# Run-time skipping of empty expert tiles on the compute engines, in both passes of the expert phase

A Trainium2 kernel in raw Bass for eight cores, reviewed for correctness before it was run.

## The reference

~~~python
import numpy as np
import jax
import jax.numpy as jnp
def _softmax(x, axis=-1):
    return jax.nn.softmax(x, axis=axis)
def _gelu(x):
    return jax.nn.gelu(x, approximate=True)
def _silu(x):
    return jax.nn.silu(x)
def _sigmoid(x):
    return jax.nn.sigmoid(x)
def _layernorm(x, axis=-1, eps=1e-5):
    m = jnp.mean(x, axis=axis, keepdims=True)
    v = jnp.var(x, axis=axis, keepdims=True)
    return (x - m) / jnp.sqrt(v + eps)
def _scatter_add(tgt, idx, src, axis=0):
    return tgt.at[idx].add(src)
def _segment_sum(src, seg, n):
    return jax.ops.segment_sum(src, seg, n)
kernel_name = 'mk_seq_postln_d1_jaxref_1024_1dc81e'
def setup_inputs(seed: int = 0):
    np.random.seed(seed)
    _w = jnp.asarray
    def _L0_attn_setup():
        import jax, jax.numpy as jnp
        import numpy as np
        N_HEADS = 16
        CHUNK = 128
        def _phi(x):
            return jax.nn.elu(x) + 1.0
        key = jax.random.key(seed)
        ks = jax.random.split(key, 5)
        d = 1024
        scale = (2.0 / (d + d)) ** 0.5
        W = lambda k: jax.random.normal(k, (d, d), jnp.float32) * scale
        return {'x': jax.random.normal(ks[0], (4, 4096, d), jnp.float32), 'Wq': W(ks[1]), 'bq': jnp.zeros((d,), jnp.float32), 'Wk': W(ks[2]), 'bk': jnp.zeros((d,), jnp.float32), 'Wv': W(ks[3]), 'bv': jnp.zeros((d,), jnp.float32), 'Wo': W(ks[4]), 'bo': jnp.zeros((d,), jnp.float32)}
    _L0_attn_in = _L0_attn_setup()
    def _L0_ffn_setup():
        import jax, jax.numpy as jnp
        import numpy as np
        TOP_K = 2
        key = jax.random.key(seed)
        k1, k2, k3 = jax.random.split(key, 3)
        B, S, H, E = (4, 2048, 1024, 8)
        x = jax.random.normal(k1, (B, S, H), dtype=jnp.float32)
        gate_w = jax.random.normal(k2, (E, H), dtype=jnp.float32) / np.sqrt(H)
        gate_b = jnp.zeros((E,), dtype=jnp.float32)
        expert_w = jax.random.normal(k3, (E, H, H), dtype=jnp.float32) / np.sqrt(H)
        expert_b = jnp.zeros((E, H), dtype=jnp.float32)
        return {'x': x, 'gate_w': gate_w, 'gate_b': gate_b, 'expert_w': expert_w, 'expert_b': expert_b}
    _L0_ffn_in = _L0_ffn_setup()
    _d = {
        "L0_attn_x": _L0_attn_in["x"],
        "L0_attn_Wq": _L0_attn_in["Wq"],
        "L0_attn_bq": _L0_attn_in["bq"],
        "L0_attn_Wk": _L0_attn_in["Wk"],
        "L0_attn_bk": _L0_attn_in["bk"],
        "L0_attn_Wv": _L0_attn_in["Wv"],
        "L0_attn_bv": _L0_attn_in["bv"],
        "L0_attn_Wo": _L0_attn_in["Wo"],
        "L0_attn_bo": _L0_attn_in["bo"],
        "L0_ffn_gate_w": _L0_ffn_in["gate_w"],
        "L0_ffn_gate_b": _L0_ffn_in["gate_b"],
        "L0_ffn_expert_w": _L0_ffn_in["expert_w"],
        "L0_ffn_expert_b": _L0_ffn_in["expert_b"],
    }
    _x0 = _d["L0_attn_x"]
    _d["L0_attn_x"] = jax.random.normal(jax.random.fold_in(jax.random.key(seed), 1), (8, 4096, 1024), dtype=_x0.dtype)
    del _x0
    return _d
def reference(L0_attn_x, L0_attn_Wq, L0_attn_bq, L0_attn_Wk, L0_attn_bk, L0_attn_Wv, L0_attn_bv, L0_attn_Wo, L0_attn_bo, L0_ffn_gate_w, L0_ffn_gate_b, L0_ffn_expert_w, L0_ffn_expert_b):
    def _L0_attn_ref(x, Wq, bq, Wk, bk, Wv, bv, Wo, bo):
        import jax, jax.numpy as jnp
        import numpy as np
        N_HEADS = 16
        CHUNK = 128
        def _phi(x):
            return jax.nn.elu(x) + 1.0
        b, s, dm = x.shape
        h = N_HEADS
        d = dm // h
        def proj(W, bias):
            y = x @ W.T + bias
            return y.reshape(b, s, h, d).transpose(0, 2, 1, 3).reshape(b * h, s, d)
        q = _phi(proj(Wq, bq))
        k = _phi(proj(Wk, bk))
        v = proj(Wv, bv)
        C = CHUNK
        n = s // C
        to_chunks = lambda t: t.reshape(b * h, n, C, d).transpose(1, 0, 2, 3)
        qc, kc, vc = (to_chunks(q), to_chunks(k), to_chunks(v))
        mask = jnp.tril(jnp.ones((C, C), bool))
        def step(carry, inp):
            S, z = carry
            qi, ki, vi = inp
            scores = jnp.einsum('bqd,bkd->bqk', qi, ki)
            scores = jnp.where(mask, scores, jnp.zeros((), scores.dtype))
            num = jnp.einsum('bqk,bkd->bqd', scores, vi) + jnp.einsum('bqd,bde->bqe', qi, S)
            kcum = jnp.cumsum(ki, axis=1) + z[:, None, :]
            den = jnp.sum(qi * kcum, axis=-1, keepdims=True)
            out = num / den
            S2 = S + jnp.einsum('bkd,bke->bde', ki, vi)
            z2 = z + ki.sum(axis=1)
            return ((S2, z2), out)
        init = (jnp.zeros((b * h, d, d), x.dtype), jnp.zeros((b * h, d), x.dtype))
        _, outs = jax.lax.scan(step, init, (qc, kc, vc))
        out = outs.transpose(1, 0, 2, 3).reshape(b, h, s, d).transpose(0, 2, 1, 3).reshape(b, s, dm)
        return out @ Wo.T + bo
    def _L0_ffn_ref(x, gate_w, gate_b, expert_w, expert_b):
        import jax, jax.numpy as jnp
        import numpy as np
        TOP_K = 2
        gates = jax.nn.softmax(jnp.einsum('bsh,eh->bse', x, gate_w) + gate_b, axis=-1)
        top_gates, top_idx = jax.lax.top_k(gates, TOP_K)
        expert_out = jnp.einsum('bsh,eoh->bseo', x, expert_w) + expert_b
        selected = jnp.take_along_axis(expert_out, top_idx[..., None], axis=2)
        return (selected * top_gates[..., None]).sum(axis=2)
    x = L0_attn_x
    x = _layernorm(x + _L0_attn_ref(x, L0_attn_Wq, L0_attn_bq, L0_attn_Wk, L0_attn_bk, L0_attn_Wv, L0_attn_bv, L0_attn_Wo, L0_attn_bo), axis=-1)
    x = _layernorm(x + _L0_ffn_ref(x, L0_ffn_gate_w, L0_ffn_gate_b, L0_ffn_expert_w, L0_ffn_expert_b), axis=-1)
    return x
~~~

## The kernel before

This version passed the check below.

Parts that the change does not touch are left out, as marked.

~~~python
import numpy as np
from contextlib import ExitStack
import concourse.bass as bass
import concourse.mybir as mybir
from concourse.bass_utils import run_bass_kernel_spmd
F32 = mybir.dt.float32
BF16 = mybir.dt.bfloat16
I32 = mybir.dt.int32
U32 = mybir.dt.uint32
AF = mybir.ActivationFunctionType
ALU = mybir.AluOpType
AX = mybir.AxisListType
S = 4096
DM = 1024
NE = 8
KB = 8
NCH = 32
NSC = 8
CAP = 4096
NROW = NE * CAP + 128
NT = 39
NDYN = 31
FW = 1048
F_TOK, F_POS, F_GATE = 1040, 1041, 1043
BW = 1040
OOB = 1 << 20
EPS = 1e-5
W_AT = 16512
ORDER = [0, 1, 2, 4, 5, 6, 3, 7]
C_TRI, C_IOTA, C_B16, C_B32, C_P, C_T1 = 0, 128, 144, 160, 176, 177
C_BQ, C_BK, C_BV, C_GB, C_GW, C_TOK = 178, 186, 194, 202, 210, 274
C_N = 306
class Streams:
    def __init__(self, nc, es):
        self.nc = nc
        self.es = es
        self.q = {k: [] for k in ("PE", "DVE", "ACT", "POOL", "SP")}
        self.sem = {}
        self.seen = {k: {} for k in self.q}
    def _sem(self, name):
        if name not in self.sem:
            self.sem[name] = [self.es.enter_context(self.nc.semaphore(name)), 0]
        return self.sem[name]
    def wait(self, eng, *toks):
        for tok in toks:
            if tok is None or tok[1] <= 0:
                continue
            name, val = tok
            if self.seen[eng].get(name, 0) >= val:
                continue
            self.seen[eng][name] = val
            h = self._sem(name)[0]
            self.q[eng].append(lambda e, h=h, v=val: e.wait_ge(h, v))
    def op(self, eng, fn, inc=None, k=1):
        if inc is None:
            self.q[eng].append(fn)
            return None
        s = self._sem(inc)
        s[1] += k
        h = s[0]
        self.q[eng].append(lambda e, fn=fn, h=h, k=k: fn(e).then_inc(h, k))
        return (inc, s[1])
    def last(self, name):
        return (name, self._sem(name)[1])
def build():
    nc = bass.Bass("TRN2", target_bir_lowering=False)
    ext = lambda n, sh, d=F32: nc.dram_tensor(n, sh, d, kind="ExternalInput").ap()
    dx = ext("x", [S, DM])
    dxt = ext("xt", [NSC, 128, KB, 512])
    dw = [ext(n, [128, KB, DM]) for n in ("wq", "wk", "wv", "wo")]
    dew = ext("ew", [NE, 128, KB, DM])
    deb = ext("eb", [NE, DM])
    dbo = ext("bo", [128, DM])
    dcb = ext("cb", [128, C_N])
    dcc = ext("cc", [128, 256])
    dout = nc.dram_tensor("out", [S, DM], F32, kind="ExternalOutput").ap()
    drm = lambda n, sh, d: nc.dram_tensor(n, sh, d, kind="Internal").ap()
    escr = drm("escr", [NE, 128, KB * DM], BF16)
    xs = drm("xs", [NROW, BW], BF16)
    xfd = drm("xfd", [NROW, FW], F32)
    y2d = drm("y2d", [S, DM], F32)
    es = ExitStack()
    sb = lambda n, sh, d: es.enter_context(nc.sbuf_tensor(n, sh, d))
    W = [sb(f"W{k}", [128, 8 * DM], BF16) for k in range(KB)]
    wcol = lambda m, k, c0, n: W[k][:, m * DM + c0: m * DM + c0 + n]
    xt = [[wcol(4, k, j * 512, 512) for k in range(KB)] for j in range(2)]
    qt = [[wcol(5, f, j * 512, 512) for f in range(KB)] for j in range(2)]
    kt = [[wcol(6, f, j * 512, 512) for f in range(KB)] for j in range(2)]
    msc = [[wcol(7, 2 * j + hf, 0, 1024) for hf in range(2)] for j in range(2)]
    attn = [wcol(7, 4 + j, 0, 1024) for j in range(2)]
    attnT = [wcol(7, 6 + j, 0, 1024) for j in range(2)]
    AR = sb("AR", [128, 18120], F32)
    ar_at = [0]
    def area(n, d=F32):
        per = 1 if d == F32 else 2
        lo = ar_at[0] * per
        ar_at[0] += n // per
        return (AR[:] if d == F32 else AR[:].bitcast(d))[:, lo:lo + n]
    vext_t = area(8320, BF16)
    vext = lambda j, c: vext_t[:, j * 4160 + c * 1040: j * 4160 + (c + 1) * 1040]
# ... lines 101 to 111 left out
    NXT, NXF, NY = 6, 8, 4
    xTb = [area(1024, BF16) for j in range(NXT)]
    XF = [area(FW) for j in range(NXF)]
    Y = [area(1024) for j in range(NY)]
    xb = [area(1040, BF16) for j in range(2)]
    R = [XF[6 + j // 2].bitcast(BF16)[:, j % 2 * BW:(j % 2 + 1) * BW] for j in range(4)] + xb
    assert ar_end == 18120 and ar_at[0] <= ar_end - FW
    S_f = sb("S_f", [128, 520], F32)
    cb = sb("cbs", [128, C_N], F32)
    id_b = sb("id_b", [128, 128], BF16)
# ... lines 122 to 124 left out
    eb16 = sb("eb16", [48, 512], BF16)
    tok_i = sb("tok_i", [128, 32], I32)
    acc16 = [sb(f"acc16{j}", [128, 16], BF16) for j in range(2)]
    lnst = [sb(f"lnst{j}", [128, 12], F32) for j in range(3)]
    mnv = [sb(f"mnv{j}", [128, 2], F32) for j in range(3)]
    rstd = [sb(f"rstd{j}", [128, 1], F32) for j in range(3)]
    nmr = [sb(f"nmr{j}", [128, 1], F32) for j in range(3)]
    epst = sb("epst", [128, 1], F32)
    first_exp = sb("first_exp", [128, 1], F32)
    nht = sb("nht", [128, 1], F32)
    rden = [sb(f"rden{j}", [128, 16], F32) for j in range(2)]
    lg = [sb(f"lg{j}", [128, 8], F32) for j in range(2)]
    ngm = [sb(f"ngm{j}", [128, 1], F32) for j in range(2)]
    eg = [sb(f"eg{j}", [128, 8], F32) for j in range(2)]
    sg = [sb(f"sg{j}", [128, 1], F32) for j in range(2)]
    rg = [sb(f"rg{j}", [128, 1], F32) for j in range(2)]
    t8 = [sb(f"t8{j}", [128, 8], F32) for j in range(2)]
    ix8 = [sb(f"ix8{j}", [128, 8], U32) for j in range(2)]
    ixf = [sb(f"ixf{j}", [128, 2], F32) for j in range(2)]
    oh = [sb(f"oh{j}", [128, 16], BF16) for j in range(2)]
    pr = [sb(f"pr{j}", [128, 16], F32) for j in range(2)]
    wT = [sb(f"wT{j}", [48, 128], BF16) for j in range(2)]
    st16 = lambda i: S_f[:, i * 16:(i + 1) * 16]
    st16i = lambda i: S_f[:].bitcast(I32)[:, i * 16:(i + 1) * 16]
    nf, cum, le, len_, pp, pidx = [st16(i) for i in range(6)]
    ni, nx, up, pad_i = [st16i(i) for i in range(6, 10)]
    ecol, scol = S_f[:, 160:162], S_f[:, 162:164]
    tab = S_f[:].bitcast(I32)[:, 164:168]
    PS = es.enter_context(nc.psum_tensor("PS", [128, 4096], F32))
    PSB = PS[:].bitcast(BF16)
    bank = lambda b, n=512: PS[:, b * 512: b * 512 + n]
    bankb = lambda b: PSB[:, b * 1024:(b + 1) * 1024]
    Q = Streams(nc, es)
    bfree = {b: [] for b in range(8)}
    ring = [0]
    def take():
        b = 4 + ring[0] % 4
        ring[0] += 1
        Q.wait("PE", *bfree[b])
        return b
    def dma(eng, sem, out, in_):
        return Q.op(eng, lambda e: e.dma_start(out, in_), inc=sem, k=16)
    limits = {}
    def limit(e, n):
        if n not in limits:
            r = e.alloc_register(f"limit{n}")
            e.reg_mov(r, n)
            limits[n] = r
        return limits[n]
    def scatter(sem, out, idx, in_, last):
        return Q.op("POOL", lambda e: e.indirect_dma_start(
            out=out, out_offset=bass.IndirectOffsetOnAxis(ap=idx, axis=0),
            in_=in_, in_offset=None, bounds_check=limit(e, last), oob_is_err=False),
            inc=sem, k=16)
    def gather(sem, out, in_, idx, last):
        return Q.op("POOL", lambda e: e.indirect_dma_start(
            out=out, out_offset=None, in_=in_,
            in_offset=bass.IndirectOffsetOnAxis(ap=idx, axis=0),
            bounds_check=limit(e, last), oob_is_err=False), inc=sem, k=16)
    v_cb = dma("SP", "dcb", cb[:], dcb)
    dma("POOL", "dcc", id_b[:], dcc[:, 0:128])
    v_cc = dma("POOL", "dcc", stri_b[:], dcc[:, 128:256])
# ... lines 187 to 190 left out
    xt_tok = {0: None}
    Q.wait("SP", first[5])
    v_bo = dma("SP", "dbo", cbc, dbo)
    def load_xt(s, free):
        Q.wait("POOL", *free)
# ... lines 196 to 204 left out
    for r in range(4):
        v_eb = dma("POOL", "deb", eb16[r // 2 * 32 + r % 2 * 8:r // 2 * 32 + r % 2 * 8 + 8, :],
                   deb[:, r // 2 * 512:(r // 2 + 1) * 512])
    v_eps = Q.op("DVE", lambda e: e.memset(epst[:], EPS), inc="cdv")
    Q.wait("ACT", v_eps)
    Q.op("ACT", lambda e: e.activation(first_exp[:], epst[:], AF.Exp), inc="cac")
    Q.op("DVE", lambda e: e.memset(vext_t, 1.0), inc="cdv")
    Q.op("DVE", lambda e: e.memset(S_f[:], 0.0), inc="cdv")
    Q.op("DVE", lambda e: e.memset(S_b[0], 0.0), inc="cdv")
    Q.op("DVE", lambda e: e.memset(S_b[1], 0.0), inc="cdv")
    Q.op("DVE", lambda e: e.memset(ones_b[:], 1.0), inc="cdv")
    Q.op("DVE", lambda e: e.memset(nht[:], -0.5), inc="cdv")
    def make_pad(tile):
        v0 = Q.op("DVE", lambda e: e.memset(tile, 0.0), inc="cdv")
        Q.wait("DVE", v0)
        Q.op("DVE", lambda e: e.memset(tile.bitcast(I32)[:, 512:513], OOB), inc="cdv")
        return Q.op("DVE", lambda e: e.memset(
            tile.bitcast(I32)[:, F_TOK:F_TOK + 1], OOB), inc="cdv")
    v_pad = make_pad(padt)
    for j in range(3):
# ... lines 225 to 240 left out
    def init_rows(e_i, after):
        r = slice(e_i * CAP, e_i * CAP + 128)
        Q.wait("SP", v_pad, after)
        dma("SP", "dini", xs[r, :], zb0)
        ini_tok[0] = dma("SP", "dini", xfd[r, :], padt)
        xf_free[3] = [ini_tok[0]]
    qt_tok = [[None] * KB, [None] * KB]
# ... lines 248 to 255 left out
    def unit_mm(s, u, b, k):
# ... lines 257 to 261 left out
        else:
            c, hh = (u - 16) // 2, u % 2
            lt = xt[j][k][:, c * 128:(c + 1) * 128]
            rh = wcol(2, k, hh * 512, 512)
        return Q.op("PE", lambda e: e.matmul(bank(b), lt, rh, start=(k == 0),
                                             stop=(k == KB - 1)),
                    inc="cpe" if k == KB - 1 else None)
    def unit_out(s, u, b, vpe):
        j = s % 2
        unit_done[(s, u)] = vpe
        if u < 16:
# ... lines 273 to 279 left out
            Q.wait("ACT", vpe, et_free[i])
            Q.op("ACT", lambda e: e.activation(e1, bank(b), AF.Exp, bias=bc), inc="cac")
            va = Q.op("ACT", lambda e: e.activation(e2, bank(b), AF.Relu, bias=bc),
                      inc="cac")
            bfree[b] = [va]
            Q.wait("DVE", va, *(qt_free, kt_free)[m][j])
            vd = Q.op("DVE", lambda e: e.scalar_tensor_tensor(
                dst, e1, 1.0, e2, ALU.min, ALU.add), inc="cdv")
            et_free[i] = vd
            (qt_tok, kt_tok)[m][j][f] = vd
        else:
            c, hh = (u - 16) // 2, u % 2
            dst = vext(j, c)[:, hh * 520:(hh + 1) * 520].rearrange(
                "p (h w) -> p h w", w=65)[:, :, 0:64]
            Q.wait("ACT", vpe, *v_free[j][c])
            va = Q.op("ACT", lambda e: e.activation(
                dst, bank(b).rearrange("p (h w) -> p h w", w=64), AF.Copy), inc="cac")
            bfree[b] = [va]
            v_tok[j][c][hh] = va
    def unit(s, u):
        b = take()
# ... lines 301 to 348 left out
    def preset_x0(g):
        Q.wait("SP", *(et_free if own(g) else [x0_free[g % 2]]), c_tok[0])
        x0_set[g] = dma("SP", f"dc{g % 2 + 2 * own(g)}", x0b(g), cbc)
    def add_x0(g):
        Q.wait("POOL", x0_set[g])
        x0_add[g] = Q.op("POOL", lambda e: e.dma_start(
            x0b(g), dx[g * 128:(g + 1) * 128, :], accum_op=ALU.add),
            inc=f"dx{g % 2 + 2 * own(g)}", k=16)
    def stage_kt(g):
# ... lines 358 to 395 left out
    def stage_numden(g):
# ... lines 397 to 427 left out
        vr = Q.op("DVE", lambda e: e.reciprocal(
            rden[j][:].rearrange("p (b h w) -> p b h w", h=4, w=1),
            num[:, :, :, 64:65]), inc="cdv")
        Q.wait("DVE", vr, attn_free[j])
        vd = Q.op("DVE", lambda e: e.tensor_tensor(
            attn[j].rearrange("p (b h w) -> p b h w", h=4, w=64),
# ... lines 434 to 484 left out
    def stage_oproj(g):
# ... lines 486 to 488 left out
        for hh in range(2):
# ... lines 490 to 501 left out
            bfree[b] = [vr]
            Q.wait("DVE", vr)
            vb = Q.op("DVE", lambda e, sl=sl, hh=hh: e.bn_stats(
                lnst[y][:, hh * 6:(hh + 1) * 6], xf[x][:, sl]), inc="cdv")
            x0_free[j] = vr
        attnT_free[j] = vpe
        Q.wait("DVE", vb)
        va = Q.op("DVE", lambda e: e.bn_aggr(mnv[y][:], lnst[y][:]), inc="cdv")
        Q.wait("POOL", va)
        ve = Q.op("POOL", lambda e: e.tensor_tensor(
            rstd[y][:], mnv[y][:, 1:2], epst[:], ALU.add), inc="cpl")
        Q.wait("POOL", ve)
        vp = Q.op("POOL", lambda e: e.tensor_tensor(
            rstd[y][:], rstd[y][:], nht[:], ALU.pow), inc="cpl")
# ... lines 516 to 567 left out
    def stage_top2(g):
# ... lines 569 to 571 left out
        vt = Q.op("DVE", lambda e: e.max(t8[j][:], eg[j][:]), inc="cdv")
        Q.wait("DVE", vr, vt)
        vi = Q.op("DVE", lambda e: e.max_index(ix8[j][:], t8[j][:], eg[j][:]), inc="cdv")
        vg = Q.op("DVE", lambda e: e.tensor_scalar(
# ... lines 576 to 584 left out
        oh_tok[g] = vo
        Q.wait("DVE", vo)
        fac_tok[g] = Q.op("DVE", lambda e: e.tensor_tensor(
            xf[x][:, 1024:1040].rearrange("p (l e) -> p l e", e=8),
# ... lines 589 to 591 left out
    def stage_rank(g):
# ... lines 593 to 600 left out
        acc_tok[1 - j] = Q.op("DVE", lambda e: e.tensor_tensor(
            acc16[1 - j][:], acc16[j][:], oh[j][:], ALU.add), inc="cdv")
        acc_free[j] = vpe
        Q.wait("DVE", vpe, meta_tok[g])
        vp = Q.op("DVE", lambda e: e.tensor_tensor(
            pr[j][:], bank(b, 16), oh[j][:], ALU.mult), inc="cdv")
        bfree[b] = [vp]
        oh_free[j] = [vpe]
        Q.wait("DVE", vp)
        vq = Q.op("DVE", lambda e: e.tensor_reduce(
            ixf[j][:], pr[j][:].rearrange("p (l e) -> p l e", e=8), AX.X, ALU.add),
            inc="cdv")
        Q.wait("DVE", vq)
        pos_tok[g] = Q.op("DVE", lambda e: e.tensor_copy(
            xf[x].bitcast(I32)[:, F_POS:F_POS + 2], ixf[j][:]), inc="cdv")
    def stage_meta(g):
        x, z = g % 4, g % 3
        Q.wait("POOL", *xf_free[x])
        Q.op("POOL", lambda e: e.tensor_copy(
            xf[x].bitcast(I32)[:, F_TOK:F_TOK + 1], tok_i[:, g:g + 1]), inc="cpl")
        Q.wait("POOL", *x1b_free[z])
        meta_tok[g] = Q.op("POOL", lambda e: e.tensor_copy(
            x1b[z].bitcast(I32)[:, 512:513], tok_i[:, g:g + 1]), inc="cpl")
    def stage_scatter(g):
        x, z = g % 4, g % 3
        xi = xf[x].bitcast(I32)
        Q.wait("POOL", ini_tok[0], pos_tok[g], x1b_tok[g], meta_tok[g])
        v1 = scatter(f"dsb{z}", xs, xi[:, F_POS + 1:F_POS + 2], x1b[z], NE * CAP - 1)
        Q.wait("POOL", ln_tok[g], fac_tok[g])
        v2 = scatter(f"dsf{x}", xfd, xi[:, F_POS:F_POS + 1], xf[x], NE * CAP - 1)
        x1b_free[z] = x1b_free[z] + [v1]
        xf_free[x] = [v1, v2]
    acc_free = [None, None]
    cast_n = [0]
    def cast_expert(n):
        for _ in range(n):
            i = cast_n[0]
            if i >= NE * KB:
                return
            cast_n[0] += 1
            e_i, k = i // KB, i % KB
            dma("POOL", "des", escr[e_i, :, k * 1024:(k + 1) * 1024], dew[e_i, :, k, :])
    c_tok = [None]
    def make_c():
        Q.wait("PE", v_bvb, wo_tok)
        Q.wait("DVE", v_bo)
        vd = None
        for hh in range(2):
            b = take()
            for k in range(KB):
                vpe = Q.op("PE", lambda e, b=b, k=k, hh=hh: e.matmul(
                    bank(b), x1b[0][:, k * 128:(k + 1) * 128],
                    wcol(3, k, hh * 512, 512),
                    start=(k == 0), stop=(k == KB - 1)),
                    inc="cpe" if k == KB - 1 else None)
            sl = slice(hh * 512, (hh + 1) * 512)
            Q.wait("DVE", vpe)
            vd = Q.op("DVE", lambda e, b=b, sl=sl: e.tensor_tensor(
                cbc[:, sl], bank(b), cbc[:, sl], ALU.add), inc="cdv")
            bfree[b] = [vd]
        x1b_free[0] = [vpe]
        c_tok[0] = vd
    def units_of(g):
        s, c = g // 4, g % 4
        out = [(s, 18 + 2 * c), (s, 19 + 2 * c)] if c < 3 else []
        if s + 1 < NSC:
            out += ([(s + 1, 4 * c + i) for i in range(4)] if s else
                    [(s + 1, 8 + 2 * c + i) for i in range(2)])
            if c == 3:
                out += [(s + 1, 16), (s + 1, 17)]
        return out
    w_tok = {}
    def load_w(e_i, c0=0, n=DM):
        for k in range(KB):
            w_tok[e_i] = dma("SP", f"dw{e_i}", wcol(e_i, k, c0, n),
                             escr[e_i, :, k * DM + c0:k * DM + c0 + n])
    def load_experts(g):
        if g == NCH - 6:
            Q.wait("SP", Q.last("des"), unit_done[(NSC - 1, 7)])
            load_w(0)
        if g == NCH - 5:
            Q.wait("SP", unit_done[(NSC - 1, 15)], Q.last("cpe"))
            load_w(1)
        if g == NCH - 4:
            for e_i in (4, 5, 6):
                load_w(e_i, 0, 512)
        if g == NCH - 2:
            Q.wait("SP", unit_done[(NSC - 1, 23)])
            load_w(2)
            load_w(4, 512, 512)
        if g == NCH:
            Q.wait("SP", attnT_free[(NCH - 1) % 2])
            load_w(3)
        if g == NCH - 1:
            Q.wait("SP", sb_free[NCH % 2])
            for e_i in (5, 6):
                load_w(e_i, 512, 512)
    for g in range(NCH + 3):
# ... lines 699 to 701 left out
        def nxt():
            for su in units:
                unit(*su)
                return
        late = g >= NCH - 4
        if on(1) and g >= NCH:
# ... lines 708 to 768 left out
    vt = Q.op("PE", lambda e: e.matmul(bank(b, 16), ones_b[:], acc16[NCH % 2][:],
                                       start=True, stop=True), inc="cpe")
    def dve(fn, *toks):
        Q.wait("DVE", *toks)
        return Q.op("DVE", fn, inc="cdv")
    Q.wait("DVE", *sb_tok[NCH - 2])
    P1 = cb[:, C_P:C_P + 1]
    B16 = cb[:, C_B16:C_B16 + 16]
    v3 = lambda t_: t_.rearrange("p (l e) -> p l e", e=8)
    v = dve(lambda e: e.tensor_tensor(nf, bank(b, 16), B16, ALU.subtract), vt)
    bfree[b] = [v]
    v_nf = v
    v = dve(lambda e: e.tensor_scalar(ni, nf, 1.0, -1.0, ALU.max, op1=ALU.add), v)
    v = dve(lambda e: e.tensor_scalar(nx, ni, 7, None, ALU.arith_shift_right), v)
    v_nx = v
    v = dve(lambda e: e.tensor_copy(v3(cum)[:, :, 0:1], v3(nx)[:, :, 0:1]), v)
    for i in range(1, 8):
        v = dve(lambda e, i=i: e.tensor_tensor(
            v3(cum)[:, :, i:i + 1], v3(cum)[:, :, i - 1:i], v3(nx)[:, :, i:i + 1],
            ALU.add), v)
    v = dve(lambda e: e.tensor_scalar(le, cum, P1, None, ALU.is_le), v)
    v1 = dve(lambda e: e.tensor_reduce(ecol, v3(le), AX.X, ALU.add), v)
    v = dve(lambda e: e.tensor_tensor(len_, le, nx, ALU.mult), v)
    v = dve(lambda e: e.tensor_reduce(scol, v3(len_), AX.X, ALU.add), v)
    v = dve(lambda e: e.tensor_scalar(
        scol, scol, -128.0, cb[:, C_T1:C_T1 + 1], ALU.mult, op1=ALU.add), v)
    v = dve(lambda e: e.scalar_tensor_tensor(
        scol, ecol, float(CAP), scol, ALU.mult, ALU.add), v, v1)
    dve(lambda e: e.tensor_scalar(tab[:, 0:2], scol, float(NE * CAP), None, ALU.min), v)
    v_tab = dve(lambda e: e.tensor_scalar(
        tab[:, 2:4], ecol, 7.0, float(DM), ALU.min, op1=ALU.mult), v1)
    v = dve(lambda e: e.tensor_scalar(up, nf, 127.0, None, ALU.add), v_nf)
    v = dve(lambda e: e.tensor_scalar(
        up, up, 7, 7, ALU.arith_shift_right, op1=ALU.logical_shift_left), v)
    v1 = dve(lambda e: e.tensor_scalar(pp, nf, P1, None, ALU.add), v_nf)
    v = dve(lambda e: e.tensor_tensor(pidx, pp, up, ALU.is_ge), v, v1)
    v1 = dve(lambda e: e.tensor_tensor(pp, pp, B16, ALU.add), v)
    v = dve(lambda e: e.scalar_tensor_tensor(
        pidx, nf, 128.0, pidx, ALU.is_lt, ALU.add), v)
    v_pi = dve(lambda e: e.scalar_tensor_tensor(
        pad_i, pidx, float(OOB), pp, ALU.mult, ALU.add), v, v1)
    Q.wait("DVE", *xf_free[0])
    v_pad = make_pad(xf[0])
    Q.wait("POOL", v_pi, v_pad)
    zb = xf[0].bitcast(BF16)[:, 0:BW]
    for e_i in range(NE):
        v_padn = scatter("dpn", xs, pad_i[:, 8 + e_i:9 + e_i], zb, NE * CAP - 1)
    tk = [ix8[j][:].bitcast(I32)[:, i:i + 1] for j in range(2) for i in range(3)]
    for name in ("dsb0", "dsb1", "dsb2", "dini"):
        Q.wait("SP", Q.last(name))
    fA = [Q.last(n) for n in ("dsf0", "dsf1", "dsf2", "dsf3", "cac", "cdv", "cpl")]
    xT_free = [[] for _ in range(NXT)]
    pair_free = {i: bfree[2 * i] + bfree[2 * i + 1] for i in range(4)}
    names = [0]
    def value(e, ap, top):
        names[0] += 1
        r = e.alloc_register(f"v{names[0]}")
        e.reg_load(r, ap)
        return e.snap(r, donate=True, min_val=0, max_val=top)
    def drop(e, exprs):
        vals = e.get_value_cache()
        for x in exprs:
            e.free_register(vals.lookup(x).val)
    def at_row(e, t, col, width, size, fn, start=0):
        if t < 8:
            r = ORDER[t] * CAP
            return fn(slice(r, r + 128))
        v = value(e, tab[t - 8:t - 7, col:col + 1], NE * CAP)
        ins = fn(bass.ds(v, 128))
        x = v * width + start if start else v * width
        drop(e, [x * size, x] + ([v * width] if start else []) + [v])
        return ins
    ring_of = lambda t, lst: (t if lst else t + NT) % NXT
    xT_tok = {}
    def expert_mm(t, lst, pi):
        i = ring_of(t, lst)
        Q.wait("PE", *pair_free[pi])
        Q.wait("PE", xT_tok[(t, lst)])
        if lst == 1:
            if t < 8:
                Q.wait("PE", w_tok[ORDER[t]])
        else:
            Q.wait("PE", wT_tok[t])
        if t >= 8:
            Q.wait("PE", v_tab)
        def run(e):
            v = None
            if t >= 8:
                v = value(e, tab[t - 8:t - 7, 2 + lst:3 + lst], 7 * DM)
            mm = None
            for hh in range(0 if lst else 2):
                rows = slice(hh * 32, hh * 32 + 16)
                e.matmul(bank(2 * pi + hh), wT[t % 2][rows, :], eb16[rows, :],
                         start=True, stop=False)
            for c in range(16):
                k, hh = c // 2, c % 2
                w = (wcol(ORDER[t], k, hh * 512, 512) if t < 8 else
                     W[k][:, bass.ds(v + hh * 512 if hh else v, 512)])
                mm = e.matmul(bank(2 * pi + hh), xTb[i][:, k * 128:(k + 1) * 128], w,
                              start=(lst == 1 and k == 0), stop=(k == KB - 1))
                if t >= 8:
                    x = v + 512 if hh else v
                    drop(e, [x * 2 + (W_AT + k * 16384)])
            if t >= 8:
                drop(e, [(v + 512) * 2, v + 512, v * 2, v])
            return mm
        vpe = Q.op("PE", run, inc="cpe")
        xT_free[i] = [vpe]
        return vpe
    y2_tok = [None] * NY
    tk_tok, tk_free = {}, [[] for _ in tk]
    r_tok, r_free = {}, [[] for _ in R]
    dsf = [Q.last(n) for n in ("dsf0", "dsf1", "dsf2", "dsf3")]
    turned = lambda t: t < 8 or t % 2 == 0
    tb, nturn = [bfree[6], bfree[7]], [0]
    def load_second(t):
        i, n = ring_of(t, 1), t % len(R)
        if t >= 8:
            Q.wait("SP", v_tab, v_padn)
        if turned(t):
            Q.wait("SP", *r_free[n], *(dsf if n > 3 else []))
            r_tok[t] = Q.op("SP", lambda e: at_row(
                e, t, 1, BW, 2, lambda rows: e.dma_start(R[n], xs[rows, :])),
                inc=f"dr{n}", k=16)
            return
        Q.wait("SP", *xT_free[i])
        xT_tok[(t, 1)] = Q.op("SP", lambda e: at_row(
            e, t, 1, BW, 2, lambda rows: e.dma_start_transpose(
                xTb[i].rearrange("p (k m) -> p k m", m=128), xs[rows, 0:1024])),
            inc=f"dT{i}", k=16)
        Q.wait("SP", *tk_free[n])
        tk_tok[t] = Q.op("SP", lambda e: at_row(
            e, t, 1, BW // 2, 4, lambda rows: e.dma_start(
                tk[n], xs.bitcast(I32)[rows, 512:513],
                allow_slow_non_contiguous=True), 512), inc=f"dtk{n}", k=16)
    def turn_second(t):
        i, n, b = ring_of(t, 1), t % len(R), nturn[0] % 2
        nturn[0] += 1
        Q.wait("PE", r_tok[t], *tb[b])
        for k in range(KB):
            vpe = Q.op("PE", lambda e, k=k: e.transpose(
                bankb(6 + b)[:, k * 128:(k + 1) * 128], R[n][:, k * 128:(k + 1) * 128], Id),
                inc="cpe" if k == KB - 1 else None)
        r_free[n] = [vpe]
        Q.wait("DVE", vpe, *xT_free[i])
        xT_tok[(t, 1)] = Q.op("DVE", lambda e: e.tensor_copy(xTb[i], bankb(6 + b)),
                              inc="cdv")
        tb[b] = [xT_tok[(t, 1)]]
    xf_tok, xf_out = {}, [None] * NXF
    def load_first(t):
        i = t % NXF
        Q.wait("SP", *fA, xf_out[i])
        if i >= 6:
            for j in range(4):
                Q.wait("SP", *r_free[j])
        if t >= 8:
            Q.wait("SP", v_tab, v_padf)
        xf_tok[t] = Q.op("SP", lambda e: at_row(
            e, t, 0, FW, 4, lambda rows: e.dma_start(XF[i], xfd[rows, :])),
            inc=f"df{i}", k=16)
    AHEAD, AHEADF = 5, 6
    Q.wait("SP", attnT_free[(NCH - 1) % 2], pos_tok[NCH - 1])
    for t in range(AHEAD):
        load_second(t)
    load_w(7)
    for name in ("dsf0", "dsf1", "dsf2", "dsf3"):
        Q.wait("ACT", Q.last(name))
    Q.wait("ACT", Q.last("cpe"), Q.last("cpl"), Q.last("cdv"))
    turn_second(0)
    for t in range(NT):
        pi, i, n = t % 3, t % NY, t % len(R)
        if t + AHEAD < NT:
            load_second(t + AHEAD)
        if t >= 12 and t % 4 == 0 and (t - 12) // 4 < AHEADF:
            load_first((t - 12) // 4)
        if t + 1 < NT and turned(t + 1):
            turn_second(t + 1)
        vpe = expert_mm(t, 1, pi)
        Q.wait("ACT", vpe, y2_tok[i])
        va = Q.op("ACT", lambda e, pi=pi, i=i: e.activation(
            Y[i], PS[:, pi * 1024:(pi + 1) * 1024], AF.Copy), inc="cac")
        pair_free[pi] = [va]
        Q.wait("POOL", va, r_tok[t] if turned(t) else tk_tok[t])
        idx = R[n].bitcast(I32)[:, 512:513] if turned(t) else tk[n]
        y2_tok[i] = scatter(f"dy{i}", y2d, idx, Y[i], S - 1)
        (r_free if turned(t) else tk_free)[n].append(y2_tok[i])
        if t >= 10 and t % 3 == 1 and (t - 10) // 3 < NE:
            e_i = (t - 10) // 3
            v_padf = scatter("dpf", xfd, pad_i[:, e_i:e_i + 1], xf[0], NE * CAP - 1)
    g_tok, g_free = {}, [None] * NY
    Q.wait("POOL", *y2_tok)
    xb_tok, xb_free = {}, [r_free[4], r_free[5]]
    wT_tok = {}
    tb_free = tb[0] + tb[1]
    def gather_y2(t):
        i = t % NY
        Q.wait("POOL", xf_tok[t], g_free[i])
        g_tok[t] = gather(f"dg{i}", Y[i], y2d,
                          XF[t % NXF].bitcast(I32)[:, F_TOK:F_TOK + 1], S - 1)
    def cast_first(t):
        j = t % 2
        Q.wait("ACT", xf_tok[t], *xb_free[j])
        xb_tok[t] = Q.op("ACT", lambda e: e.activation(
            xb[j], XF[t % NXF][:, 0:1040], AF.Copy), inc="cac")
    def turn_first(t):
        nonlocal tb_free
        j, i = t % 2, ring_of(t, 0)
        Q.wait("PE", xb_tok[t], *tb_free)
        for r in (0, 32):
            Q.op("PE", lambda e, r=r: e.transpose(
# ... lines 979 to 984 left out
        Q.wait("ACT", vpe, *xT_free[i])
        xT_tok[(t, 0)] = Q.op("ACT", lambda e: e.activation(
            xTb[i], bankb(6), AF.Copy), inc="cac")
        Q.wait("DVE", vpe, *xT_free[ring_of(t - 2, 0)])
        wT_tok[t] = Q.op("DVE", lambda e: e.tensor_copy(
            wT[j][:], bankb(7)[0:48, 0:128]), inc="cdv")
        tb_free = [xT_tok[(t, 0)], wT_tok[t]]
    def put_out(t, vo):
        i = t % NXF
        Q.wait("POOL", vo)
        xf_out[i] = scatter(f"do{i}", dout, XF[i].bitcast(I32)[:, F_TOK:F_TOK + 1],
                            XF[i][:, 0:1024], S - 1)
    st_free = [None] * 3
    Q.wait("PE", v_eb)
    for t in range(2):
        gather_y2(t)
    cast_first(0)
    cast_first(1)
    turn_first(0)
    vn = {}
    for t in range(NT + 2):
        if t + 2 < NT:
            gather_y2(t + 2)
        if t + 1 < NT:
            turn_first(t + 1)
        if t + 2 < NT:
            cast_first(t + 2)
        if t > 1:
            x, val = (t - 2) % 3, XF[(t - 2) % NXF][:, 0:1024]
            Q.wait("ACT", vn[t - 2])
            vo = Q.op("ACT", lambda e, x=x, val=val: e.activation(
                val, val, AF.Identity, bias=nmr[x][:, 0:1], scale=rstd[x][:, 0:1]),
                inc="cac")
            st_free[x] = vo
            put_out(t - 2, vo)
        if t + AHEADF < NT:
            load_first(t + AHEADF)
        if t >= NT:
            continue
        pi, i, j, x = t % 3, t % NXF, t % NY, t % 3
        val = XF[i][:, 0:1024]
        vpe = expert_mm(t, 0, pi)
        Q.wait("DVE", g_tok[t], xf_tok[t], xb_tok[t])
        v1 = Q.op("DVE", lambda e, i=i, j=j, val=val: e.scalar_tensor_tensor(
            val, Y[j], XF[i][:, F_GATE + 1:F_GATE + 2], val, ALU.mult, ALU.add), inc="cdv")
        g_free[j] = v1
        Q.wait("DVE", vpe, v1)
        v2 = Q.op("DVE", lambda e, i=i, pi=pi, val=val: e.scalar_tensor_tensor(
            val, PS[:, pi * 1024:(pi + 1) * 1024], XF[i][:, F_GATE:F_GATE + 1], val,
            ALU.mult, ALU.add), inc="cdv")
        pair_free[pi] = [v2]
        Q.wait("DVE", v2, st_free[x])
        for hh in range(2):
            vb = Q.op("DVE", lambda e, i=i, x=x, hh=hh: e.bn_stats(
                lnst[x][:, hh * 6:(hh + 1) * 6], XF[i][:, hh * 512:(hh + 1) * 512]),
                inc="cdv")
        Q.wait("DVE", vb)
        va = Q.op("DVE", lambda e, x=x: e.bn_aggr(mnv[x][:], lnst[x][:]), inc="cdv")
        Q.wait("POOL", va, st_free[x])
        ve = Q.op("POOL", lambda e, x=x: e.tensor_tensor(
            rstd[x][:], mnv[x][:, 1:2], epst[:], ALU.add), inc="cpl")
        Q.wait("POOL", ve)
        vr = Q.op("POOL", lambda e, x=x: e.tensor_tensor(
            rstd[x][:], rstd[x][:], nht[:], ALU.pow), inc="cpl")
        Q.wait("POOL", vr)
        vn[t] = Q.op("POOL", lambda e, x=x: e.tensor_scalar(
            nmr[x][:], mnv[x][:, 0:1], rstd[x][:, 0:1], -1.0, ALU.mult, op1=ALU.mult),
            inc="cpl")
    for i in range(NXF):
        Q.wait("POOL", Q.last(f"do{i}"))
    with nc.Block() as block:
        @block.tensor
        def _(eng):
            for f in Q.q["PE"]:
                f(eng)
        @block.vector
        def _(eng):
            for f in Q.q["DVE"]:
                f(eng)
        @block.scalar
        def _(eng):
            for f in Q.q["ACT"]:
                f(eng)
        @block.gpsimd
        def _(eng):
            for f in Q.q["POOL"]:
                f(eng)
        @block.sync
        def _(eng):
            for f in Q.q["SP"]:
                f(eng)
    es.close()
    return nc
def _prep_shared(inputs):
    f = np.float32
    a = lambda n: np.asarray(inputs[n], f)
    blk = lambda w: np.ascontiguousarray(w.T.reshape(KB, 128, DM).transpose(1, 0, 2))
    ew = a("L0_ffn_expert_w")
    cb = np.zeros((128, C_N), f)
    p = np.arange(128)
    cb[:, C_TRI:C_TRI + 128] = np.triu(np.ones((128, 128)))
    cb[:, C_IOTA:C_IOTA + 16] = np.tile(np.arange(8), 2)
    cb[:, C_B16:C_B16 + 16] = np.tile(np.arange(8) * CAP, 2)
    cb[:, C_B32:C_B32 + 16] = np.tile(np.arange(8) * (CAP // 128), 2)
    cb[:, C_P] = p
    cb[:, C_T1] = 128 * (p + 1)
    cb[:, C_BQ:C_BQ + 8] = a("L0_attn_bq").reshape(KB, 128).T
    cb[:, C_BK:C_BK + 8] = a("L0_attn_bk").reshape(KB, 128).T
    cb[:, C_BV:C_BV + 8] = a("L0_attn_bv").reshape(KB, 128).T
    cb[:, C_GB:C_GB + 8] = a("L0_ffn_gate_b")[None, :]
    cb[:, C_GW:C_GW + 64] = a("L0_ffn_gate_w").T.reshape(KB, 128, NE).transpose(
        1, 0, 2).reshape(128, 64)
    cb[:, C_TOK:C_TOK + 32] = np.arange(S).reshape(32, 128).T
    return {
        "wq": blk(a("L0_attn_Wq")), "wk": blk(a("L0_attn_Wk")),
        "wv": blk(a("L0_attn_Wv")), "wo": blk(a("L0_attn_Wo")),
# ... lines 1101 to 1107 left out
def kernel(**inputs):
# ... lines 1109 to 1112 left out
    for i in range(8):
        m = dict(sh)
        m["x"] = np.ascontiguousarray(x[i])
        m["xt"] = np.ascontiguousarray(
            x[i].T.reshape(KB, 128, NSC, 512).transpose(2, 1, 0, 3))
        in_maps.append(m)
    res = run_bass_kernel_spmd(nc, in_maps, core_ids=list(range(8)))
    return np.stack([res.results[i]["out"] for i in range(8)], axis=0)
~~~

## The change

Each routing list fills between 32 and 39 tiles of 128 tokens, but the kernel always computes all 39. The change writes the true tile count of each list to `ntile`, loads it into a register on PE, DVE, ACT and POOL, and wraps the work of tiles 32 to 38 in an `If_lt`/`Else`. An engine that skips a tile waits for its own earlier increments and then adds the increments the tile would have made, so every token value fixed at build time stays valid. Loads, gathers and scatters still run for every tile, and empty tiles carry out-of-range row indices that drop their writes.

~~~diff
--- before.py
+++ after.py
@@ -1,6 +1,7 @@
 import numpy as np
-from contextlib import ExitStack
+from contextlib import ExitStack, contextmanager
+from itertools import groupby
 import concourse.bass as bass
 import concourse.mybir as mybir
 from concourse.bass_utils import run_bass_kernel_spmd
 F32 = mybir.dt.float32
@@ -36,12 +37,24 @@
         self.es = es
         self.q = {k: [] for k in ("PE", "DVE", "ACT", "POOL", "SP")}
         self.sem = {}
         self.seen = {k: {} for k in self.q}
+        self.cond = {}
+        self.count = {}
     def _sem(self, name):
         if name not in self.sem:
             self.sem[name] = [self.es.enter_context(self.nc.semaphore(name)), 0]
         return self.sem[name]
+    @contextmanager
+    def tile(self, lst, t, engines=("PE", "DVE", "ACT")):
+        if t < S // 128:
+            yield
+            return
+        outer = {k: dict(self.seen[k]) for k in engines}
+        self.cond = {k: (lst, t) for k in engines}
+        yield
+        self.cond = {}
+        self.seen.update(outer)
     def wait(self, eng, *toks):
         for tok in toks:
             if tok is None or tok[1] <= 0:
                 continue
@@ -49,20 +62,42 @@
             if self.seen[eng].get(name, 0) >= val:
                 continue
             self.seen[eng][name] = val
             h = self._sem(name)[0]
-            self.q[eng].append(lambda e, h=h, v=val: e.wait_ge(h, v))
+            self.q[eng].append((self.cond.get(eng), lambda e, h=h, v=val: e.wait_ge(h, v), None))
     def op(self, eng, fn, inc=None, k=1):
         if inc is None:
-            self.q[eng].append(fn)
+            self.q[eng].append((self.cond.get(eng), fn, None))
             return None
         s = self._sem(inc)
+        h, was = s
         s[1] += k
-        h = s[0]
-        self.q[eng].append(lambda e, fn=fn, h=h, k=k: fn(e).then_inc(h, k))
+        self.q[eng].append((self.cond.get(eng), lambda e, fn=fn, h=h, k=k: fn(e).then_inc(h, k),
+                            (h, was, k)))
         return (inc, s[1])
     def last(self, name):
         return (name, self._sem(name)[1])
+    def count_tiles(self, eng, lst, ap):
+        def load(e):
+            r = e.alloc_register(f"count{lst}")
+            e.reg_load(r, ap)
+            self.count[(eng, lst)] = r
+        self.op(eng, load)
+    def emit(self, eng, e):
+        for cond, group in groupby(self.q[eng], key=lambda x: x[0]):
+            group = list(group)
+            if cond is None:
+                for _, fn, _ in group:
+                    fn(e)
+                continue
+            with e.If_lt(self.count[(eng, cond[0])], cond[1] + 1):
+                for h, incs in groupby([x[2] for x in group if x[2]], key=lambda x: x[0]):
+                    incs = list(incs)
+                    e.wait_ge(h, incs[0][1])
+                    e.sem_inc(h, sum(x[2] for x in incs))
+            with e.Else():
+                for _, fn, _ in group:
+                    fn(e)
 def build():
     nc = bass.Bass("TRN2", target_bir_lowering=False)
     ext = lambda n, sh, d=F32: nc.dram_tensor(n, sh, d, kind="ExternalInput").ap()
     dx = ext("x", [S, DM])
@@ -149,8 +184,9 @@
     nf, cum, le, len_, pp, pidx = [st16(i) for i in range(6)]
     ni, nx, up, pad_i = [st16i(i) for i in range(6, 10)]
     ecol, scol = S_f[:, 160:162], S_f[:, 162:164]
     tab = S_f[:].bitcast(I32)[:, 164:168]
+    ntile = S_f[:].bitcast(I32)[:, 168:170]
     PS = es.enter_context(nc.psum_tensor("PS", [128, 4096], F32))
     PSB = PS[:].bitcast(BF16)
     bank = lambda b, n=512: PS[:, b * 512: b * 512 + n]
     bankb = lambda b: PSB[:, b * 1024:(b + 1) * 1024]
@@ -794,8 +830,10 @@
         scol, scol, -128.0, cb[:, C_T1:C_T1 + 1], ALU.mult, op1=ALU.add), v)
     v = dve(lambda e: e.scalar_tensor_tensor(
         scol, ecol, float(CAP), scol, ALU.mult, ALU.add), v, v1)
     dve(lambda e: e.tensor_scalar(tab[:, 0:2], scol, float(NE * CAP), None, ALU.min), v)
+    dve(lambda e: e.tensor_scalar(
+        ntile, v3(cum)[:, :, 7:8].rearrange("p l e -> p (l e)"), 8.0, None, ALU.add), v1)
     v_tab = dve(lambda e: e.tensor_scalar(
         tab[:, 2:4], ecol, 7.0, float(DM), ALU.min, op1=ALU.mult), v1)
     v = dve(lambda e: e.tensor_scalar(up, nf, 127.0, None, ALU.add), v_nf)
     v = dve(lambda e: e.tensor_scalar(
@@ -816,8 +854,12 @@
     tk = [ix8[j][:].bitcast(I32)[:, i:i + 1] for j in range(2) for i in range(3)]
     for name in ("dsb0", "dsb1", "dsb2", "dini"):
         Q.wait("SP", Q.last(name))
     fA = [Q.last(n) for n in ("dsf0", "dsf1", "dsf2", "dsf3", "cac", "cdv", "cpl")]
+    for eng in ("PE", "DVE", "ACT", "POOL"):
+        Q.wait(eng, v_tab)
+        for lst in range(2):
+            Q.count_tiles(eng, lst, ntile[0:1, lst:lst + 1])
     xT_free = [[] for _ in range(NXT)]
     pair_free = {i: bfree[2 * i] + bfree[2 * i + 1] for i in range(4)}
     names = [0]
     def value(e, ap, top):
@@ -941,18 +983,20 @@
             load_second(t + AHEAD)
         if t >= 12 and t % 4 == 0 and (t - 12) // 4 < AHEADF:
             load_first((t - 12) // 4)
         if t + 1 < NT and turned(t + 1):
-            turn_second(t + 1)
-        vpe = expert_mm(t, 1, pi)
-        Q.wait("ACT", vpe, y2_tok[i])
-        va = Q.op("ACT", lambda e, pi=pi, i=i: e.activation(
-            Y[i], PS[:, pi * 1024:(pi + 1) * 1024], AF.Copy), inc="cac")
-        pair_free[pi] = [va]
-        Q.wait("POOL", va, r_tok[t] if turned(t) else tk_tok[t])
-        idx = R[n].bitcast(I32)[:, 512:513] if turned(t) else tk[n]
-        y2_tok[i] = scatter(f"dy{i}", y2d, idx, Y[i], S - 1)
-        (r_free if turned(t) else tk_free)[n].append(y2_tok[i])
+            with Q.tile(1, t + 1):
+                turn_second(t + 1)
+        with Q.tile(1, t):
+            vpe = expert_mm(t, 1, pi)
+            Q.wait("ACT", vpe, y2_tok[i])
+            va = Q.op("ACT", lambda e, pi=pi, i=i: e.activation(
+                Y[i], PS[:, pi * 1024:(pi + 1) * 1024], AF.Copy), inc="cac")
+            pair_free[pi] = [va]
+            Q.wait("POOL", va, r_tok[t] if turned(t) else tk_tok[t])
+            idx = R[n].bitcast(I32)[:, 512:513] if turned(t) else tk[n]
+            y2_tok[i] = scatter(f"dy{i}", y2d, idx, Y[i], S - 1)
+            (r_free if turned(t) else tk_free)[n].append(y2_tok[i])
         if t >= 10 and t % 3 == 1 and (t - 10) // 3 < NE:
             e_i = (t - 10) // 3
             v_padf = scatter("dpf", xfd, pad_i[:, e_i:e_i + 1], xf[0], NE * CAP - 1)
     g_tok, g_free = {}, [None] * NY
@@ -1005,75 +1049,75 @@
     for t in range(NT + 2):
         if t + 2 < NT:
             gather_y2(t + 2)
         if t + 1 < NT:
-            turn_first(t + 1)
+            with Q.tile(0, t + 1):
+                turn_first(t + 1)
         if t + 2 < NT:
-            cast_first(t + 2)
+            with Q.tile(0, t + 2):
+                cast_first(t + 2)
         if t > 1:
-            x, val = (t - 2) % 3, XF[(t - 2) % NXF][:, 0:1024]
-            Q.wait("ACT", vn[t - 2])
-            vo = Q.op("ACT", lambda e, x=x, val=val: e.activation(
-                val, val, AF.Identity, bias=nmr[x][:, 0:1], scale=rstd[x][:, 0:1]),
-                inc="cac")
-            st_free[x] = vo
-            put_out(t - 2, vo)
+            with Q.tile(0, t - 2):
+                x, val = (t - 2) % 3, XF[(t - 2) % NXF][:, 0:1024]
+                Q.wait("ACT", vn[t - 2])
+                vo = Q.op("ACT", lambda e, x=x, val=val: e.activation(
+                    val, val, AF.Identity, bias=nmr[x][:, 0:1], scale=rstd[x][:, 0:1]),
+                    inc="cac")
+                st_free[x] = vo
+                put_out(t - 2, vo)
         if t + AHEADF < NT:
             load_first(t + AHEADF)
         if t >= NT:
             continue
-        pi, i, j, x = t % 3, t % NXF, t % NY, t % 3
-        val = XF[i][:, 0:1024]
-        vpe = expert_mm(t, 0, pi)
-        Q.wait("DVE", g_tok[t], xf_tok[t], xb_tok[t])
-        v1 = Q.op("DVE", lambda e, i=i, j=j, val=val: e.scalar_tensor_tensor(
-            val, Y[j], XF[i][:, F_GATE + 1:F_GATE + 2], val, ALU.mult, ALU.add), inc="cdv")
-        g_free[j] = v1
-        Q.wait("DVE", vpe, v1)
-        v2 = Q.op("DVE", lambda e, i=i, pi=pi, val=val: e.scalar_tensor_tensor(
-            val, PS[:, pi * 1024:(pi + 1) * 1024], XF[i][:, F_GATE:F_GATE + 1], val,
-            ALU.mult, ALU.add), inc="cdv")
-        pair_free[pi] = [v2]
-        Q.wait("DVE", v2, st_free[x])
-        for hh in range(2):
-            vb = Q.op("DVE", lambda e, i=i, x=x, hh=hh: e.bn_stats(
-                lnst[x][:, hh * 6:(hh + 1) * 6], XF[i][:, hh * 512:(hh + 1) * 512]),
-                inc="cdv")
-        Q.wait("DVE", vb)
-        va = Q.op("DVE", lambda e, x=x: e.bn_aggr(mnv[x][:], lnst[x][:]), inc="cdv")
-        Q.wait("POOL", va, st_free[x])
-        ve = Q.op("POOL", lambda e, x=x: e.tensor_tensor(
-            rstd[x][:], mnv[x][:, 1:2], epst[:], ALU.add), inc="cpl")
-        Q.wait("POOL", ve)
-        vr = Q.op("POOL", lambda e, x=x: e.tensor_tensor(
-            rstd[x][:], rstd[x][:], nht[:], ALU.pow), inc="cpl")
-        Q.wait("POOL", vr)
-        vn[t] = Q.op("POOL", lambda e, x=x: e.tensor_scalar(
-            nmr[x][:], mnv[x][:, 0:1], rstd[x][:, 0:1], -1.0, ALU.mult, op1=ALU.mult),
-            inc="cpl")
+        with Q.tile(0, t):
+            pi, i, j, x = t % 3, t % NXF, t % NY, t % 3
+            val = XF[i][:, 0:1024]
+            vpe = expert_mm(t, 0, pi)
+            Q.wait("DVE", g_tok[t], xf_tok[t], xb_tok[t])
+            v1 = Q.op("DVE", lambda e, i=i, j=j, val=val: e.scalar_tensor_tensor(
+                val, Y[j], XF[i][:, F_GATE + 1:F_GATE + 2], val, ALU.mult, ALU.add), inc="cdv")
+            g_free[j] = v1
+            Q.wait("DVE", vpe, v1)
+            v2 = Q.op("DVE", lambda e, i=i, pi=pi, val=val: e.scalar_tensor_tensor(
+                val, PS[:, pi * 1024:(pi + 1) * 1024], XF[i][:, F_GATE:F_GATE + 1], val,
+                ALU.mult, ALU.add), inc="cdv")
+            pair_free[pi] = [v2]
+            Q.wait("DVE", v2, st_free[x])
+            for hh in range(2):
+                vb = Q.op("DVE", lambda e, i=i, x=x, hh=hh: e.bn_stats(
+                    lnst[x][:, hh * 6:(hh + 1) * 6], XF[i][:, hh * 512:(hh + 1) * 512]),
+                    inc="cdv")
+            Q.wait("DVE", vb)
+            va = Q.op("DVE", lambda e, x=x: e.bn_aggr(mnv[x][:], lnst[x][:]), inc="cdv")
+        with Q.tile(0, t, ("POOL",)):
+            Q.wait("POOL", va, st_free[x])
+            ve = Q.op("POOL", lambda e, x=x: e.tensor_tensor(
+                rstd[x][:], mnv[x][:, 1:2], epst[:], ALU.add), inc="cpl")
+            Q.wait("POOL", ve)
+            vr = Q.op("POOL", lambda e, x=x: e.tensor_tensor(
+                rstd[x][:], rstd[x][:], nht[:], ALU.pow), inc="cpl")
+            Q.wait("POOL", vr)
+            vn[t] = Q.op("POOL", lambda e, x=x: e.tensor_scalar(
+                nmr[x][:], mnv[x][:, 0:1], rstd[x][:, 0:1], -1.0, ALU.mult, op1=ALU.mult),
+                inc="cpl")
     for i in range(NXF):
         Q.wait("POOL", Q.last(f"do{i}"))
     with nc.Block() as block:
         @block.tensor
         def _(eng):
-            for f in Q.q["PE"]:
-                f(eng)
+            Q.emit("PE", eng)
         @block.vector
         def _(eng):
-            for f in Q.q["DVE"]:
-                f(eng)
+            Q.emit("DVE", eng)
         @block.scalar
         def _(eng):
-            for f in Q.q["ACT"]:
-                f(eng)
+            Q.emit("ACT", eng)
         @block.gpsimd
         def _(eng):
-            for f in Q.q["POOL"]:
-                f(eng)
+            Q.emit("POOL", eng)
         @block.sync
         def _(eng):
-            for f in Q.q["SP"]:
-                f(eng)
+            Q.emit("SP", eng)
     es.close()
     return nc
 def _prep_shared(inputs):
     f = np.float32
~~~

## The check

The check is the build for the chip, then a run in the instruction-level simulator with its race detector on. The run must end, and the outputs must be finite and agree with the reference within bounds. The ways it can end:

A. it passes
B. a data race: two accesses to the same memory (SBUF, PSUM or DRAM) that nothing orders, a PSUM bank conflict among them
C. a semaphore race: a wait that different increments can meet, or an increment or clear that is not ordered with a wait and can change what the wait sees
D. deadlock or hang: instructions wait on each other for ever, whether the build finds the cycle, the simulator stops, or the run times out
E. NaN or inf turns up in an output or on the way
F. wrong values: finite, but they differ from the reference by more than the check allows
G. a read of memory that was never written or still holds another tile's data, or an access out of bounds
H. the build refuses the kernel: no space, an operand or instruction that the hardware rules do not allow, or a check of the builder such as low-precision accumulation
I. the chip stops the program with an error

## The review, before the run

**Count and condition.** `ntile` is `cum[7] + 8`, and a slot is empty when `t - 8 >= cum[7]`. `If_lt(count, t + 1)` therefore agrees with `tab`. `tile` leaves t < 32 unconditional, which is right because 4096 tokens need at least 32 tiles. For eight roughly random expert sizes the count is usually 35 to 37, so tile 38 is almost always skipped and 37 nearly always. `ntile` sits in columns 168:170, after `tab`. It is produced before `v_tab` on the same `cdv` sequence, and every reader waits for `v_tab`.

**Engine semaphores.** `cpe`, `cac`, `cdv` and `cpl` each have one incrementing engine. The skip arm does `wait_ge(h, incs[0][1])` and then `sem_inc` of the sum. In the first pass the main block of a tile adds 5 on DVE and 3 on POOL, so totals match and stay in order. `seen` is restored after each conditional region, so no later wait is wrongly elided. `limit()` registers are first loaded outside any branch. No deadlock found.

**PSUM.** Pairs 0 to 2 and banks 6 and 7 are released by `cac`/`cdv` tokens, and the skip arm waits for the engine's earlier reads. Safe.

**Waits dropped with the skipped work.** The skip arm keeps only the engine's wait on its own semaphore. Waits on DMA semaphores that other code relied on transitively are lost.

1. `dy{i}`. `Q.wait("ACT", vpe, y2_tok[i])` is now only in the `Else`, while POOL's `scatter(f"dy{i}", ...)` stays unconditional.
   - Before, scatter t+4 could not start until scatter t had landed, because ACT waited for it before producing `va`. Now a skipped t+4 gets `va` at once.
   - For tile 38, POOL waits only for `va` and `r_tok[38]`. That load waits for `y2_tok` of tile 32, through `r_free[2]`, and nothing waits for tile 34. Scatters 34 and 38 can both be in flight on `dy2`.
   - `dy2` counts tiles 2, 6, …, 34, so tile 34 ends at 9 × 16 = 144 and tile 38 at 160. `xb_free[0]` is `r_free[4]`, which holds tile 34's token, so the unconditional `cast_first(0)` makes ACT wait for `dy2 >= 144`.
   - From 128, increments of either scatter can meet that wait. ACT may then overwrite `xb[0]` (`R[4]`) while scatter 34 still needs its indices.
   - With a count of 36 or less, `dy0` repeats this. SP's `load_second(38)` waits for 144 from tile 32 while tile 36 can be incrementing.
   - The Trainium skill's "DMA: Bandwidth & Descriptors" describes this case: two transfers in flight on one semaphore can satisfy a wait meant for the first.

2. `dT{i}`. For odd t past 8, SP transposes into `xTb[i]`, and `Q.wait("PE", xT_tok[(t, lst)])` observed its completion.
   - A skipped tile 37 advances `cpe` without that wait, and `xT_free[1]` is just that `cpe` token.
   - In the next pass, ACT writes `xTb[1]` for tile 4. That `cpe` token does not order that after the transpose. Tile 35 and `xTb[5]` behave alike against tile 2.
   - In time the transpose has long finished, but formally this may be an unordered write pair. It comes after item 1.

3. `dg{j}`. A skipped tile 34 or earlier drops the `g_tok` wait that stood between gathers t and t+4 into one `Y`. This needs a count of 34 or less, which is rare.

**Safe.** `R[n]` and `tk[n]` reuse still includes the `y2` token, and POOL waits for `r_tok`/`tk_tok` before the scatter. `put_out` reads `XF` after POOL's own `xf_tok` wait in `gather_y2`. Empty tiles carry out-of-range indices, so values should not change.

**Build.** The merge of a size-1 dimension in `rearrange("p l e -> p (l e)")` with stride 8, and `reg_load` on further engines, are small risks.

Least trust: the `dy` semaphores, where `y2_tok[i]` is waited for only in the `Else` under an unconditional scatter. The change passes only if the detector treats DMAs of one queue as completing in order.

A 0.16, B 0.25, C 0.42, D 0.03, E 0.01, F 0.02, G 0.02, H 0.08, I 0.01

Forecast: C

## The result

The version failed with a semaphore race.

~~~text
SemaphoreRace: Pool (I-15401) increments semaphore 163:dy3 from 128 to 144 and is not ordered after SP (I-16406)'s wait for it >= 128, which can be met by Pool (I-15388) (incremented it to 128) and also by this update: on hardware the wait may pass after either.
~~~

## The repair

A later version passed the same check. Against the failing version:

~~~diff
--- before.py
+++ after.py
@@ -57,19 +57,20 @@
     def wait(self, eng, *toks):
         for tok in toks:
             if tok is None or tok[1] <= 0:
                 continue
             name, val = tok
             if self.seen[eng].get(name, 0) >= val:
                 continue
             self.seen[eng][name] = val
             h = self._sem(name)[0]
-            self.q[eng].append((self.cond.get(eng), lambda e, h=h, v=val: e.wait_ge(h, v), None))
+            self.q[eng].append((self.cond.get(eng), lambda e, h=h, v=val: e.wait_ge(h, v),
+                                 (h, val, 0)))
     def op(self, eng, fn, inc=None, k=1):
         if inc is None:
             self.q[eng].append((self.cond.get(eng), fn, None))
             return None
         s = self._sem(inc)
         h, was = s
         s[1] += k
         self.q[eng].append((self.cond.get(eng), lambda e, fn=fn, h=h, k=k: fn(e).then_inc(h, k),
                             (h, was, k)))
@@ -84,22 +85,25 @@
         self.op(eng, load)
     def emit(self, eng, e):
         for cond, group in groupby(self.q[eng], key=lambda x: x[0]):
             group = list(group)
             if cond is None:
                 for _, fn, _ in group:
                     fn(e)
                 continue
             with e.If_lt(self.count[(eng, cond[0])], cond[1] + 1):
-                for h, incs in groupby([x[2] for x in group if x[2]], key=lambda x: x[0]):
-                    incs = list(incs)
-                    e.wait_ge(h, incs[0][1])
-                    e.sem_inc(h, sum(x[2] for x in incs))
+                for _, _, sem in group:
+                    if sem:
+                        h, val, k = sem
+                        if val > 0:
+                            e.wait_ge(h, val)
+                        if k:
+                            e.sem_inc(h, k)
             with e.Else():
                 for _, fn, _ in group:
                     fn(e)
 def build():
     nc = bass.Bass("TRN2", target_bir_lowering=False)
     ext = lambda n, sh, d=F32: nc.dram_tensor(n, sh, d, kind="ExternalInput").ap()
     dx = ext("x", [S, DM])
     dxt = ext("xt", [NSC, 128, KB, 512])
     dw = [ext(n, [128, KB, DM]) for n in ("wq", "wk", "wv", "wo")]
~~~

## Which parts matter

Each of these was run through the same check:

- only the part of the repair at lines 93 to 96 (from `for h, incs in groupby([x[2] for x in group if x[2]], key=lambda x: x[`) of the failing version: failed with a semaphore race, as before

## Why

**The fault.** The change makes `Q.wait("ACT", vpe, y2_tok[i])` conditional, while the scatter behind it, `y2_tok[i] = scatter(f"dy{i}", y2d, idx, Y[i], S - 1)`, still runs for every tile. In the failing version, `wait` appends its entry with `None` as the third field. The skip arm builds its list with `[x[2] for x in group if x[2]]`, so every wait queued in a skipped group vanishes. What remains is a wait on the engine's own semaphore and its increments.

**The numbers.** `i` is `t % 4`, so `dy3` serves tiles 3, 7, …, 31, 35, at 16 each. Tile 31 is the eighth and raises it from 112 to 128. Tile 35 is the ninth and raises it from 128 to 144. Those are the two Pool updates in the message.

The SP wait for 128 comes from `load_second(37)`, issued at trip 32 because `AHEAD` is 5. Tile 37 is odd, so it uses `tk[n]` with n = 37 % 6 = 1 and runs `Q.wait("SP", *tk_free[n])`. Tile 31 also has n = 1, and its token is `dy3` at 128. No other SP wait in the printed code is for 128 on `dy3`. The even tiles' tokens, in `r_free`, are on `dy0` and `dy2`.

**The order lost.** Before the change, ACT waited for `dy3 >= 128` before it produced tile 35's `va`, and Pool waited for `va`. Scatter 35 therefore began after scatter 31 had landed. When tile 35 is skipped, ACT waits only for earlier `cac` counts and increments at once.

Pool's remaining wait is `tk_tok[35]`. SP issued that load at trip 30, before its wait in `load_second(37)`. Before it issues scatter 35, Pool does not wait for scatter 31 to land. Both scatters can be in flight, and part of tile 35's 16 increments can fill the count SP wants from tile 31. SP may then overwrite `tk[1]`, the index column of scatter 31, too early.

This path needs tile 35 skipped, so list 1 had at most 35 tiles on the core where the tool stopped. That is inferred; no count is printed.

**The repair.** Two hunks work together:
- In `wait`, the third field becomes `(h, val, 0)`, so the skip arm can see the wait.
- In `emit`, the skip arm walks the group in code order, does `e.wait_ge(h, val)` for each entry, and increments only where `k` is non-zero.

A skipped ACT tile now waits for `vpe` and `y2_tok[i]` before it adds to `cac`. Scatter 35 again starts after scatter 31 has finished. This cures the race, because the old order is back.

The `emit` hunk was run alone and still failed with a semaphore race. Without the new tuple it replays only the `op` entries, as the old arm did, so the line in `wait` is necessary. That line with the old `emit` was not run. The old loop would also have called `sem_inc` with 0 for groups holding only waits. The effect of `if val > 0` on its own was not run.

**Not settled.** The tool stopped at `dy3`. Whether the same loss would have been reported on `dy0`, `dy1` or `dy2`, for the transposes into `xTb`, or for the gathers into `Y` is not shown. The repair restores the dropped waits there too.

## On a chip

The early wait can happen on a chip: the Trainium skill's "DMA: Bandwidth & Descriptors" says that when two transfers in flight share a semaphore, completions of the later one can fill the count meant for the earlier, and reports stale data seen on trn2 from this. Here SP could then reload `tk[1]` under scatter 31. Tile 37 is empty on this path and carries out-of-range indices, so scatter 31 could drop rows that `y2d` needs. Whether that scatter still reads its indices so late is not shown, so actual damage is possible but not established.

## The review in hindsight

The review chose the right letter and the right cause. The deciding step was that `Q.wait("ACT", vpe, y2_tok[i])` is "now only in the `Else`, while POOL's `scatter(f"dy{i}", ...)` stays unconditional", so that "a skipped t+4 gets `va` at once."

It has one omission and one flaw. It worked the case out for `dy2` and `dy0` and stopped there. One more step down, to a count of 35 or less, gives tiles 31 and 35 on `dy3` with the SP wait of `load_second(37)`, which is the pair reported.

It also filed the reported wait under safe: "`R[n]` and `tk[n]` reuse still includes the `y2` token". The token is included, but item 1 had just shown that a `dy` token can be met by the next scatter. `Q.wait("SP", *tk_free[n])` should have been checked with the same arithmetic.

## What to carry to other kernels

When a change makes an engine's work conditional, list the waits that go with it as well as the increments. A skip path that only keeps the counts right can drop an order that another engine's unconditional work depended on. Check first the semaphores shared by successive DMAs: if the wait that kept two of them apart is skipped, a wait on the earlier value can become ambiguous, including one that guards buffer reuse. Replaying the waits and the increments in code order on the skip path passed here.
